# A change to a kernel

A Trainium2 kernel in raw Bass for eight cores. Each change is traced through the code before it is run; then its result is given, and at the end why.

## The inputs

From the reference program:

~~~python
kernel_name = 'mk_seq_preln_d1_jaxref_1024_51de8e'
def setup_inputs(seed: int = 0):
    np.random.seed(seed)
    _w = jnp.asarray
    def _L0_attn_setup():
        import jax, jax.numpy as jnp
        import numpy as np
        B, T, D = (1, 2048, 1024)
        H = 16
        HD = D // H
        WINDOW = 128
        NEG = -10000000000.0
        def _mask(t):
            i = jnp.arange(t)[:, None]
            j = jnp.arange(t)[None, :]
            return ((j <= i) & (j >= i - WINDOW)).astype(jnp.float32)
        def _genetic_fitness(g):
            t = g.shape[2]
            dot = jnp.einsum('bhid,bhjd->bhij', g, g)
            nrm = jnp.linalg.norm(g, axis=-1)
            corr = dot / (nrm[..., :, None] * nrm[..., None, :] + 1e-08)
            corr = jnp.nan_to_num(corr, nan=0.0, posinf=1.0, neginf=-1.0)
            m = _mask(t)[None, None]
            corr = corr * m
            corr = (corr + 1.0) / 2.0
            gene_means = jnp.mean(corr, axis=3)
            denom = gene_means + 0.5
            sum_inv = jnp.sum(1.0 / denom, axis=2, keepdims=True)
            gene_fitness = 1.0 / (denom * sum_inv)
            weighted = corr * gene_fitness[..., None]
            masked = weighted * m + (1.0 - m) * NEG
            return jax.nn.softmax(masked, axis=-1)
        key = jax.random.key(seed)
        ks = jax.random.split(key, 7)
        s = 1.0 / np.sqrt(D)
        return {'x': jax.random.normal(ks[0], (B, T, D), jnp.float32), 'Wg': jax.random.normal(ks[1], (D, D), jnp.float32) * s, 'bg': jax.random.normal(ks[2], (D,), jnp.float32) * 0.01, 'Wv': jax.random.normal(ks[3], (D, D), jnp.float32) * s, 'bv': jax.random.normal(ks[4], (D,), jnp.float32) * 0.01, 'Wo': jax.random.normal(ks[5], (D, D), jnp.float32) * s, 'bo': jax.random.normal(ks[6], (D,), jnp.float32) * 0.01}
    _L0_attn_in = _L0_attn_setup()
    def _L0_ffn_setup():
        import jax, jax.numpy as jnp
        import numpy as np
        import math
        BETA = 0.9
        THRESHOLD = 1.0
        NUM_STEPS = 5
        ALPHA = 2.0
        @jax.custom_vjp
        def spike_fn(u):
            return (u > 0).astype(u.dtype)
        def _spike_fwd(u):
            return (spike_fn(u), u)
        def _spike_bwd(u, g):
            s = jnp.pi / 2.0 * ALPHA * u
            return (g * (ALPHA / 2.0) / (1.0 + s * s),)
        spike_fn.defvjp(_spike_fwd, _spike_bwd)
        key = jax.random.key(seed)
        k1, k2, k3 = jax.random.split(key, 3)
        n_embd = 1024
        x = jax.random.normal(k1, (4, 2048, n_embd), dtype=jnp.float32)
        W_fc = jax.random.normal(k2, (4 * n_embd, n_embd), dtype=jnp.float32) / math.sqrt(n_embd)
        W_proj = jax.random.normal(k3, (n_embd, 4 * n_embd), dtype=jnp.float32) / math.sqrt(4 * n_embd)
        return {'x': x, 'W_fc': W_fc, 'W_proj': W_proj}
    _L0_ffn_in = _L0_ffn_setup()
    _d = {
        "L0_attn_x": _L0_attn_in["x"],
        "L0_attn_Wg": _L0_attn_in["Wg"],
        "L0_attn_bg": _L0_attn_in["bg"],
        "L0_attn_Wv": _L0_attn_in["Wv"],
        "L0_attn_bv": _L0_attn_in["bv"],
        "L0_attn_Wo": _L0_attn_in["Wo"],
        "L0_attn_bo": _L0_attn_in["bo"],
        "L0_ffn_W_fc": _L0_ffn_in["W_fc"],
        "L0_ffn_W_proj": _L0_ffn_in["W_proj"],
    }
    _x0 = _d["L0_attn_x"]
    _d["L0_attn_x"] = jax.random.normal(jax.random.fold_in(jax.random.key(seed), 1), (8, 2048, 1024), dtype=_x0.dtype)
    del _x0
    return _d
~~~

## The kernel

This version passes the check below. Parts that the changes do not touch are left out, as marked.

~~~python
import contextlib
import numpy as np
import ml_dtypes
import concourse.bass as bass
import concourse.mybir as mybir
F32 = mybir.dt.float32
BF16 = mybir.dt.bfloat16
AF = mybir.ActivationFunctionType
ALU = mybir.AluOpType
AX = mybir.AxisListType.X
T, D, H, HD, FF = 2048, 1024, 16, 64, 4096
NT = T // 128
NC = D // 128
NF = FF // 128
BLK = 12288
NX = 7
ND = 32
BETA, THRESHOLD, NUM_STEPS = 0.9, 1.0, 5
CONST_VALS = [0.0, 1.0, 1e-8, 1e-5]
def spike_count(y):
    one, beta = np.float32(THRESHOLD), np.float32(BETA)
    mem, n = np.float32(0.0), 0
    for _ in range(NUM_STEPS):
        reset = np.float32(1.0) if mem - one > 0 else np.float32(0.0)
        mem = np.float32(np.float32(np.float32(beta * mem) + y) - reset * one)
        n += 1 if mem - one > 0 else 0
    return n
def spike_thresholds():
    found = []
    for k in range(1, NUM_STEPS + 1):
        lo, hi = 0, int(np.float32(4.0).view(np.int32))
        while hi - lo > 1:
            mid = (lo + hi) // 2
            if spike_count(np.int32(mid).view(np.float32)) >= k:
                hi = mid
            else:
                lo = mid
        found.append(float(np.int32(lo).view(np.float32)))
    return found
def build_core():
    nc = bass.Bass("TRN2", target_bir_lowering=False)
    xin = nc.dram_tensor("xin", [T, D], F32, kind="ExternalInput")
    wgT = nc.dram_tensor("wgT", [D, D], F32, kind="ExternalInput")
    wvT = nc.dram_tensor("wvT", [D, D], F32, kind="ExternalInput")
    woT = nc.dram_tensor("woT", [D, D], F32, kind="ExternalInput")
    wfcT = nc.dram_tensor("wfcT", [D, FF], F32, kind="ExternalInput")
    wprojT = nc.dram_tensor("wprojT", [FF, D], F32, kind="ExternalInput")
    bgo = nc.dram_tensor("bgo", [2, D], F32, kind="ExternalInput")
    bvp = nc.dram_tensor("bvp", [128, NC], F32, kind="ExternalInput")
    identb = nc.dram_tensor("identb", [128, 128], BF16, kind="ExternalInput")
    onesf = nc.dram_tensor("onesf", [128, 128], F32, kind="ExternalInput")
    onesb = nc.dram_tensor("onesb", [128, 64], BF16, kind="ExternalInput")
    w64 = nc.dram_tensor("w64", [128, 128], BF16, kind="ExternalInput")
    band = nc.dram_tensor("band", [128, 1024], BF16, kind="ExternalInput")
    constsI = nc.dram_tensor("constsI", [128, 4], F32, kind="ExternalInput")
    out = nc.dram_tensor("out", [T, D], F32, kind="ExternalOutput")
    x2d = nc.dram_tensor("x2d", [T, D], F32)
    xtd = nc.dram_tensor("xtd", [NT, 128, D], BF16)
    es = contextlib.ExitStack()
    def sem(name):
        return es.enter_context(nc.semaphore("sem_" + name))
    KB = 1024
    base = (nc.sbuf_base + 63) // 64 * 64
    def at(name, off, n, dt):
        return nc.alloc_sbuf_tensor_at(name, [128, n], dt, offset=base + off)
# ... lines 66 to 72 left out
    ssq = at("ssq", o + 256, 32, F32)
    rq = at("rq", o + 384, 32, F32)
# ... lines 75 to 83 left out
    band_sb = at("band_sb", o + 2784, 1024, BF16)
    w64_sb = at("w64_sb", 4864, 128, BF16)
    bandm = at("bandm", 5120, 256, BF16)
# ... lines 87 to 89 left out
    bgB = at("bgB", o + 2 * KB, 1024, F32)
# ... lines 91 to 99 left out
    wv_sb = at("wv_sb", o + 16 * KB, 8192, BF16)
    wfcA = at("wfcA", o, 4 * 4096, BF16)
    o += 32 * KB
    R1 = at("R1", o, 4 * BLK, BF16)
    wfcB = at("wfcB", o, 4 * 4096, BF16)
    bo_sb = at("bo_sb", o + 2 * (3 * BLK + 8192 + 2048), 1024, F32)
    wpA = at("wpA", o + 32 * KB, 8 * 1024, BF16)
    wpB = at("wpB", o + 48 * KB, 12 * 1024, BF16)
    hA = at("hA", o + 72 * KB, 24 * 512, BF16)
    o += 96 * KB
    w = o
    xa = [at(f"xa{i}", w + 4 * KB * i, 1024, F32) for i in range(2)]
    w += 8 * KB
    xn = [at(f"xn{i}", w + 2 * KB * i, 1024, BF16) for i in range(2)]
    w += 4 * KB
    xnT = [at(f"xnT{i if i < 2 else i + 2}", w + 2 * KB * i, 1024, BF16) for i in range(5)]
    xnT = xnT[:2] + xnTc + xnT[2:]
    w += 10 * KB
    g_sb = [at(f"g{i}", w + 4 * KB * i, 1024, F32) for i in range(2)]
    w += 8 * KB
    gsq = at("gsq", w, 1024, F32)
    w += 4 * KB
    ghat = [at(f"ghat{i}", w + 2 * KB * i, 1024, BF16) for i in range(3)]
    w += 6 * KB
    prod = at("prod", w, 1024, F32)
# ... lines 125 to 148 left out
    psT = [esb.enter_context(nc.psum_tensor(f"psT{i}", [128, 1024], BF16)) for i in range(2)]
    esb.close()
    ps = es.enter_context(nc.psum_tensor("ps", [128, 4096], F32))
    def bank(k, n=1):
        return ps[:, 512 * k:512 * (k + n)]
    SB = [6, 2]
    FB = [6, 7, 2, 3]
    YB = [4, 0]
    s_con, s_cst, s_bg, s_bo = sem("con"), sem("cst"), sem("bg"), sem("bo")
    s_bd = sem("bd")
    s_bm, s_bb = sem("bm"), sem("bb")
    s_wg = [sem("wg0"), sem("wg1")]
    s_wv = [sem("wv0"), sem("wv1")]
    s_wo, s_wfc = sem("wo"), sem("wfc")
    s_wp = [sem(f"wp{i}") for i in range(4)]
    s_x = [sem("x0"), sem("x1")]
    s_bn, s_mv, s_lv, s_rs, s_xn = sem("bn"), sem("mv"), sem("lv"), sem("rs"), sem("xn")
    s_trx, s_xT = sem("trx"), sem("xT")
    s_G, s_g, s_sq, s_ssq = sem("G"), sem("g"), sem("sq"), sem("ssq")
    s_nm, s_id, s_bs, s_li = sem("nm"), sem("id"), sem("bs"), sem("li")
    s_lq, s_rq, s_gh = sem("lq"), sem("rq"), sem("gh")
    s_W, s_pw, s_ge, s_inv = sem("W"), sem("pw"), sem("ge"), sem("inv")
    s_g2 = sem("g2")
    s_tg = [sem(f"tg{i}") for i in range(3)]
    s_tg2 = [sem(f"tg2{i}") for i in range(2)]
    s_V, s_vev, s_bvr = sem("V"), sem("vev"), sem("bvr")
    s_Vh, s_vh = sem("Vh"), sem("vh")
    s_is, s_sm, s_scl, s_cm, s_cv = sem("is"), sem("sm"), sem("scl"), sem("cm"), sem("cv")
# ... lines 177 to 192 left out
    CST = [(onesb_sb, onesb), (bvp_sb, bvp), (w64_sb, w64)]
    N_CST = 16 * (1 + len(CST))
    TH = spike_thresholds()
    def gT(t, c, r0, n=1):
        a = BLK * (t // 4) + 512 * c + 128 * (t % 4)
        return R1[r0:r0 + 64, a:a + 128 * n]
    def g2T(t, c, r0, n=1):
        a = BLK * (t // 4) + 4096 + 512 * c + 128 * (t % 4)
        return R1[r0:r0 + 64, a:a + 128 * n]
    def turned(t, second):
        a = BLK * (t // 4) + (4096 if second else 0)
        return R1[:, a:a + 4096].rearrange("p (c q) -> p c q", c=NC)[
            :, :, 128 * (t % 4):128 * (t % 4) + 128]
    def vtile(t):
        a = BLK * (t // 4) + 8192 + 1024 * (t % 4)
        return R1[:, a:a + 1024]
    def by_head(tensor, off, row):
        return bass.AP(tensor, off, [[row, 128], [1, H], [0, HD]])
    def heads(ap):
        return ap.rearrange("p (h d) -> p h d", h=H)
    def wfc(k, f):
        src, kk = (wfcA, k) if k < 4 else (wfcB, k - 4)
        return src[:, 4096 * kk + 128 * f:4096 * kk + 128 * f + 128]
    def wproj(f, nh):
        for src, f0, f1 in ((wpA, 0, 8), (wpB, 8, 20), (wpC, 20, 28), (wpD, 28, 32)):
            if f0 <= f < f1:
                return src[:, 1024 * (f - f0) + 512 * nh:1024 * (f - f0) + 512 * nh + 512]
    def hid(f):
        return hA[:, 512 * f:512 * f + 512] if f < 24 else hB[:, 512 * (f - 24):512 * (f - 23)]
    def scores(u):
        ap = bank(SB[u % 2], 2).rearrange("p (a k) -> p a k", a=2)
        return ap[:, :, 128:512] if u < 8 else ap
    def shares(tensor, u):
        ap = tensor[:].rearrange("p (a k) -> p a k", a=2)
        return ap[:, :, 128:512] if u < 8 else ap
    def gene_bank(t, nh):
        return 1 if (t, nh) == (1, 0) else 2 + nh
    def gene_count(t, nh):
        return {(0, 0): 1, (1, 0): 2, (0, 1): 3}.get((t, nh), 2 * t + nh + 1)
    def value_bank(v):
        return 4 if v < NT - 3 else 0
    def values_at(t):
        if t < 10:
            return [(v, nh) for v, nh in ((t - 4, 1), (t - 3, 0)) if v >= 0]
        return [(6, 1)] if t == 10 else [(t - 4, 0), (t - 4, 1)]
    def wait_turned(engine, t, second):
        if second:
            engine.wait_ge(s_tg2[t % 2], 16 * (t // 2 + 1))
        else:
            engine.wait_ge(s_tg[t % 3], 16 * (t // 3 + 1))
    NB = 2 * (NT - 1) + 9 + 1
    def o_chunk(d):
        return d - 5 if 0 <= d - 5 < 2 * NT else None
    def x2_chunk(d):
        return d - 6 if 0 <= d - 6 < 2 * NT else None
    def at_step(d, first):
        return (d - first) // 2 if d >= first and (d - first) % 2 == 0 and \
            (d - first) // 2 < NT else None
    def early_f(d):
        return [2 * (d - ND), 2 * (d - ND) + 1] if d >= ND else []
    N_EARLY = 2 * (NB - ND)
    def sync_program(sp):
        sp.dma_start(out=xa[0][:], in_=xin[0:128, :]).then_inc(s_x[0], 16)
        sp.dma_start(out=con_sb[:], in_=constsI[:]).then_inc(s_con, 16)
        sp.dma_start(out=ident_sb[:], in_=identb[:]).then_inc(s_id, 16)
        sp.dma_start(out=bgB[0:1, :], in_=bgo[0:1, :]).then_inc(s_bg, 16)
        sp.dma_start(out=onesf_sb[:], in_=onesf[:]).then_inc(s_bg, 16)
        sp.dma_start(out=xa[1][:], in_=xin[128:256, :]).then_inc(s_x[1], 16)
        sp.wait_ge(s_wg[1], 16)
        sp.wait_ge(s_xn, 1)
        sp.dma_start(out=xa[0][:], in_=xin[256:384, :]).then_inc(s_x[0], 16)
        sp.dma_start(out=band_sb[:, 0:256], in_=band[:, 0:256]).then_inc(s_bd, 16)
        for t in range(1, NT + 2):
            if t + 2 < NT:
                sp.wait_ge(s_xn, t + 1)
                sp.dma_start(out=xa[t % 2][:], in_=xin[128 * (t + 2):128 * (t + 3), :]
                             ).then_inc(s_x[t % 2], 16)
            if t == 6:
                sp.dma_start(out=band_sb[:, 256:1024], in_=band[:, 256:1024]).then_inc(s_cst, 16)
                for dst, src in CST:
                    sp.dma_start(out=dst[:], in_=src[:]).then_inc(s_cst, 16)
            if t == 8:
                sp.dma_start(out=bo_sb[:], in_=bass.AP(bgo, D, [[0, 128], [1, D]])
# ... lines 276 to 287 left out
        sp.dma_start_transpose(out=turned(NT - 1, True), in_=gh2[(NT - 1) % 2][:]
                               ).then_inc(s_tg2[(NT - 1) % 2], 16)
        def load_xr(tt):
            if tt >= 2:
                sp.wait_ge(s_x2, 2 * tt - 2)
            sp.dma_start(out=xr[tt % 2][:], in_=xin[128 * tt:128 * (tt + 1), :]
                         ).then_inc(s_xr[tt % 2], 16)
        def load_xT2(b):
            for i in range(2):
                sp.wait_ge(s_xst[i], 16 * 2 * b)
            if b >= 2:
                sp.wait_ge(s_F, NF * (b - 1))
            sp.dma_start(out=xT2[b % 2][:].rearrange("p (t k) -> p t k", t=4),
                         in_=xtd[4 * b:4 * b + 4, :, :].rearrange("t p k -> p t k")
                         ).then_inc(s_xT2[b], 16)
        def load_x2r(tt):
            if tt >= 2:
                sp.wait_ge(s_o, 2 * tt - 2)
            sp.wait_ge(s_x2st[tt % 2], 16 * (tt // 2 + 1))
            sp.dma_start(out=x2r[tt % 2][:], in_=x2d[128 * tt:128 * (tt + 1), :]
                         ).then_inc(s_x2r[tt % 2], 16)
        def store_xt(tt):
            sp.wait_ge(s_xt2, tt + 1)
            sp.dma_start(out=xtd[tt, :, :], in_=xt2[tt % 2][:]).then_inc(s_xst[tt % 2], 16)
# ... lines 312 to 346 left out
    def gpsimd_program(gp):
        def load_cols(dst, src, nh, s):
            gp.dma_start(out=dst[:].rearrange("p (c d) -> p c d", c=NC)[:, :, 512 * nh:512 * nh + 512],
                         in_=src[:].rearrange("(c p) d -> p c d", p=128)[:, :, 512 * nh:512 * nh + 512]
                         ).then_inc(s, 16)
        for nh in range(2):
            load_cols(wg_sb, wgT, nh, s_wg[nh])
        gp.wait_ge(s_wg[1], 16)
        gp.wait_ge(s_bd, 16)
        gp.wait_ge(s_x[0], 32)
        gp.wait_ge(s_x[1], 32)
        load_cols(wv_sb, wvT, 0, s_wv[0])
        gp.wait_ge(s_x[0], 48)
        load_cols(wv_sb, wvT, 1, s_wv[1])
        def load_wfc(k):
            dst = wfcA[:, 4096 * k:4096 * (k + 1)] if k < 4 else wfcB[:, 4096 * (k - 4):4096 * (k - 3)]
            gp.dma_start(out=dst, in_=wfcT[128 * k:128 * (k + 1), :]).then_inc(s_wfc, 16)
        for t in range(NT):
            if t == NT - 1:
                gp.wait_ge(s_G, 2 * NT)
                load_wfc(0)
                load_wfc(1)
            if 4 <= t < 12:
                c = t - 4
                gp.dma_start(out=wo_sb[:, 1024 * c:1024 * c + 1024],
                             in_=woT[128 * c:128 * c + 128, :]).then_inc(s_wo, 16)
            gp.wait_ge(s_inv, t + 1)
            gp.wait_ge(s_gh, min(t + 2, NT))
            if t >= 2:
                wait_turned(gp, t - 2, True)
            gp.tensor_tensor(heads(gh2[t % 2][:]), heads(ghat[t % 3][:]),
                             by_head(inv_sb, H * t, 256), ALU.mult).then_inc(s_g2, 1)
# ... lines 379 to 391 left out
        def load_wproj(dst, f0, f1, s):
            gp.dma_start(out=dst[:].rearrange("p (j d) -> p j d", d=1024),
                         in_=wprojT[128 * f0:128 * f1, :].rearrange("(j p) d -> p j d", p=128)
                         ).then_inc(s, 16)
# ... lines 396 to 401 left out
    def tensor_program(te):
        def turn(dst, src):
            for c in range(NC):
                mm = te.transpose(dst[:, 128 * c:128 * c + 128], src[:, 128 * c:128 * c + 128],
                                  ident_sb[:])
            return mm
        def turn_x(t):
            te.wait_ge(s_xn, t + 1)
            if t > 0:
                te.wait_ge(s_xT, t)
            turn(psT[0], xn[t % 2]).then_inc(s_trx, 1)
        def values(v, halves=(0, 1)):
            for nh in halves:
                if v == 0 and nh == 0:
                    te.wait_ge(s_bb, 1)
                elif 0 < v < NT - 3:
                    te.wait_ge(s_vev, 2 * v - 1 + nh)
                elif v == NT - 3 and nh == 0:
                    te.wait_ge(s_cv, 2)
                elif v == NT - 2:
                    te.wait_ge(s_vev, 2 * NT - 5 + nh)
                elif v == NT - 1:
                    te.wait_ge(s_vh, nh + 1)
                if v == 0:
                    te.wait_ge(s_wv[nh], 16)
                for k in range(NC):
                    mm = te.matmul(bank(value_bank(v) + nh), xnT[v % NX][:, 128 * k:128 * k + 128],
                                   wv_sb[:, 1024 * k + 512 * nh:1024 * k + 512 * nh + 512],
                                   start=(k == 0), stop=(k == NC - 1))
                mm.then_inc(s_Vh if v >= NT - 2 else s_V, 1)
        def genes(t, nh):
            if nh == 0:
                te.wait_ge(s_xT, t + 1)
            if t == 0:
                te.wait_ge(s_wg[nh], 16)
            elif t > 1 or nh == 1:
                te.wait_ge(s_g, 2 * t - 1 + nh if t > 1 else 2)
            for k in range(NC):
                mm = te.matmul(bank(gene_bank(t, nh)), xnT[t % NX][:, 128 * k:128 * k + 128],
                               wg_sb[:, 1024 * k + 512 * nh:1024 * k + 512 * nh + 512],
                               start=(k == 0), stop=(k == NC - 1))
            mm.then_inc(s_G, 1)
        def window(q):
            te.wait_ge(s_gh, q + 1)
            if q == 0:
                te.wait_ge(s_bs, 1)
            for nh in range(2):
                if q > 0:
                    te.wait_ge(s_pw, 2 * q - 1 + nh)
                    te.matmul(bank(6 + nh), bandm[:, 0:128],
                              ghat[(q - 1) % 3][:, 512 * nh:512 * nh + 512],
                              start=True, stop=False)
                te.matmul(bank(6 + nh), bandm[:, 128:256],
                          ghat[q % 3][:, 512 * nh:512 * nh + 512],
                          start=(q == 0), stop=True).then_inc(s_W, 1)
# ... lines 457 to 459 left out
        for nh in range(2):
# ... lines 461 to 463 left out
        def constant_row(nh):
            if nh == 0:
                te.wait_ge(s_xT, NT)
                te.wait_ge(s_bvr, 1)
                te.wait_ge(s_wo, 16 * NC)
            for c in range(NC):
                mm = te.matmul(bank(nh), bvrep[:, 128 * c:128 * c + 128],
                               wo_sb[:, 1024 * c + 512 * nh:1024 * c + 512 * nh + 512],
                               start=(c == 0), stop=(c == NC - 1))
            mm.then_inc(s_cm, 1)
        genes(0, 0)
        turn_x(1)
        genes(1, 0)
        genes(0, 1)
        genes(1, 1)
        window(0)
        turn_x(2)
        for t in range(2, NT):
            genes(t, 0)
            genes(t, 1)
            if t + 1 < NT:
                turn_x(t + 1)
            window(t - 1)
            for v, nh in values_at(t):
                values(v, (nh,))
        constant_row(0)
        constant_row(1)
        window(NT - 1)
        values(NT - 4)
        te.wait_ge(s_inv, NT)
        te.matmul(ps[:, 512 * 6:512 * 6 + 256], onesf_sb[:], inv_sb[:],
                  start=True, stop=True).then_inc(s_is, 1)
        values(NT - 3, (0,))
        def score(u):
            g, p = u // 8, u % 8
            qa, b0 = 2 * g, SB[u % 2]
            if g % 2 == 0:
                te.wait_ge(s_scl, 8 * (g // 2) + p + 1)
            if p == 0:
                for t in range(qa, qa + 2):
                    wait_turned(te, t, False)
                    wait_turned(te, t, True)
            if u == 0:
                te.wait_ge(s_sm, 1)
            if u == 1:
                te.wait_ge(s_g, 2 * NT)
            if u >= 2:
                te.wait_ge(s_e, u - 1)
            if qa > 0:
                for a in range(2):
                    te.matmul(bank(b0 + a)[:, 0:128], gT(qa - 1, p, 64 * a), g2T(qa, p, 64 * a),
                              start=True, stop=True)
            for a in range(2):
                te.matmul(bank(b0 + a)[:, 128:384], gT(qa, p, 64 * a), g2T(qa, p, 64 * a, 2),
                          start=True, stop=True)
            for a in range(2):
                mm = te.matmul(bank(b0 + a)[:, 384:512], gT(qa + 1, p, 64 * a),
                               g2T(qa + 1, p, 64 * a), start=True, stop=True)
            mm.then_inc(s_S, 1)
# ... lines 523 to 528 left out
                def lhs(t, a):
                    if what == "ones":
                        return onesb_sb[:]
                    return vtile(t)[:, 128 * p + 64 * a:128 * p + 64 * a + 64]
# ... lines 533 to 567 left out
        def second_matrix(b):
            for tti in range(4):
                tt = 4 * b + tti
                y0 = YB[tt % 2]
                if tt == 0:
                    te.wait_ge(s_pv, ND)
                    te.wait_ge(s_ln, ND)
                if tt == 1:
                    te.wait_ge(s_x2, 2 * NT)
                    te.wait_ge(s_xt2, NT)
                if tt >= 2:
                    te.wait_ge(s_y, 2 * tt - 2)
                order = [(f, nh) for f in range(NF) for nh in range(2)]
                if tt == NT - 1:
                    order = [(f, nh) for nh in range(2) for f in range(NF)]
                for f, nh in order:
                    if tti == 0 and nh == 0:
                        te.wait_ge(s_h, NF * b + f + 1)
                    if tt == 0 and nh == 0 and f in (0, 8, 20, 28):
                        te.wait_ge(s_wp[(0, 8, 20, 28).index(f)], 16)
                    mm = te.matmul(bank(y0 + nh), hid(f)[:, 128 * tti:128 * tti + 128],
                                   wproj(f, nh), start=(f == 0), stop=(f == NF - 1))
                    if f == NF - 1:
                        mm.then_inc(s_pj, 1)
        score(0)
        score(1)
        values(NT - 3, (1,))
        for d in range(NB):
            oc = o_chunk(d)
            if oc is not None:
# ... lines 598 to 622 left out
            if d < ND:
                if 2 * d + 3 < 2 * ND:
                    score(2 * d + 3)
                if d < 4:
                    values(NT - 2 + d // 2, (d % 2,))
                te.wait_ge(s_m, 2 * d + 2)
                if d > 0:
                    te.wait_ge(s_ln, d)
                else:
                    te.wait_ge(s_vev, 2 * NT - 6)
                if d == 1:
                    te.wait_ge(s_vev, 2 * NT - 4)
# ... lines 635 to 644 left out
            second_matrix(b)
    def vector_program(ve):
        def stats(t):
            src = xa[t % 2]
            ve.wait_ge(s_x[t % 2], 16 * (t // 2 + 1))
            if t >= 2:
                ve.wait_ge(s_mv, t - 1)
            for i in range(2):
                ve.bn_stats(st6[t % 2][:, 6 * i:6 * i + 6], src[:, 512 * i:512 * i + 512]
                            ).then_inc(s_bn, 1)
            ve.wait_ge(s_bn, 2 * t + 2)
            ve.bn_aggr(mv[:, 2 * (t % 4):2 * (t % 4) + 2], st6[t % 2][:]).then_inc(s_mv, 1)
        def shift(t):
            m = mv[:, 2 * (t % 4):2 * (t % 4) + 1]
            ve.wait_ge(s_rs, t + 1)
            ve.scalar_tensor_tensor(m, m, -1.0, rstd[:, t % 4:t % 4 + 1], ALU.mult, ALU.mult
                                    ).then_inc(s_nm, 1)
        stats(0)
        shift(0)
        stats(1)
        shift(1)
        def summed(q):
            ve.wait_ge(s_pw, 2 * q + 2)
            if q >= 2:
                ve.wait_ge(s_inv, q - 1)
            ve.tensor_reduce(gene[:, 16 * (q % 2):16 * (q % 2) + 16], heads(prod[:]), AX, ALU.add
                             ).then_inc(s_ge, 1)
        ve.wait_ge(s_bb, 1)
        for t in range(NT + 1):
            if t > 0 and t + 2 < NT:
                stats(t + 2)
            if t == 1:
                shift(2)
            if t < NT:
                for nh in range(2):
                    ve.wait_ge(s_G, gene_count(t, nh))
                    if t >= 2:
                        ve.wait_ge(s_sq, t - 1)
                    ve.tensor_tensor(g_sb[t % 2][:, 512 * nh:512 * nh + 512],
                                     bank(gene_bank(t, nh)),
                                     bgB[:, 512 * nh:512 * nh + 512], ALU.add).then_inc(s_g, 1)
            if t > 0 and t + 2 < NT:
                shift(t + 2)
            if t >= 1:
                q = t - 1
                for nh in range(2):
                    ve.wait_ge(s_W, 2 * q + nh + 1)
                    if q == NT - 1:
                        ve.wait_ge(s_ge, q)
                    ve.tensor_tensor(prod[:, 512 * nh:512 * nh + 512], bank(6 + nh),
                                     ghat[q % 3][:, 512 * nh:512 * nh + 512], ALU.mult
                                     ).then_inc(s_pw, 1)
            if t < NT:
                ve.wait_ge(s_sq, t + 1)
                ve.tensor_reduce(ssq[:, 16 * (t % 2):16 * (t % 2) + 16], heads(gsq[:]), AX, ALU.add
                                 ).then_inc(s_ssq, 1)
            if t >= 1 and t != NT - 1:
                summed(t - 1)
            if t < NT:
                ve.wait_ge(s_rq, t + 1)
                if t >= 3:
                    ve.wait_ge(s_W, 2 * (t - 1))
                    ve.wait_ge(s_g2, t - 2)
                    wait_turned(ve, t - 3, False)
                ve.tensor_tensor(heads(ghat[t % 3][:]), heads(g_sb[t % 2][:]),
                                 by_head(rq, 16 * (t % 2), 32), ALU.mult).then_inc(s_gh, 1)
            if t == NT - 1:
                summed(t - 1)
            if t == 0:
                ve.wait_ge(s_bd, 16)
                ve.tensor_scalar(bandm[:], band_sb[:, 0:256], 1.0 / (2 * T), None, ALU.mult
                                 ).then_inc(s_bs, 1)
                stats(2)
            if t == NT - 5:
                ve.wait_ge(s_cst, N_CST)
                ve.tensor_copy(bvrep[:].rearrange("p (c q) -> p c q", c=NC),
# ... lines 721 to 723 left out
        for nh in range(2):
            ve.wait_ge(s_cm, nh + 1)
            if nh == 0:
                ve.wait_ge(s_V, 2 * NT - 10)
            ve.tensor_tensor(cvec[:, 512 * nh:512 * nh + 512], bank(nh),
                             bo_sb[:, 512 * nh:512 * nh + 512], ALU.add).then_inc(s_cv, 1)
        ve.wait_ge(s_is, 1)
        ve.tensor_reduce(isum[:], ps[:, 512 * 6:512 * 6 + 256].rearrange("p (t h) -> p h t", h=H),
                         AX, ALU.add).then_inc(s_sm, 1)
        ve.wait_ge(s_sm, 1)
        ve.reciprocal(irec[:], isum[:]).then_inc(s_sm, 1)
# ... lines 735 to 740 left out
        def scaled(u):
            g, p = u // 8, u % 8
            if g % 2 == 0 and u < 2 * ND:
                if p == 0:
                    for t in range(2 * g, 2 * g + 4):
                        wait_turned(ve, t, False)
                a = BLK * (g // 2) + 512 * p
                ve.tensor_scalar(R1[:, a:a + 512], R1[:, a:a + 512], scale2[:, p:p + 1], None,
                                 ALU.mult).then_inc(s_scl, 1)
        for u in range(4):
            scaled(u)
        def masked(u):
            ve.wait_ge(s_e, u + 1)
            e = shares(e_sb[u % 4], u)
            ve.tensor_tensor(e, e, shares(band_sb, u), ALU.mult).then_inc(s_m, 1)
        def squared(F):
            b, f = F // NF, F % NF
            ve.wait_ge(s_r, F + 1)
            if f == 0 and b > 0:
                ve.wait_ge(s_pj, 8 * b)
            ve.tensor_tensor(hid(f), frb[F % 3][:], frb[F % 3][:], ALU.mult).then_inc(s_h, 1)
# ... lines 762 to 853 left out
    def scalar_program(sc):
        sc.wait_ge(s_con, 16)
        def rstd_of(t, s_in, s_mid, s_done):
            sc.wait_ge(s_in, t + 1)
            sc.activation(lnv[:, t % 4:t % 4 + 1], mv[:, 2 * (t % 4) + 1:2 * (t % 4) + 2], AF.Ln,
                          bias=1e-5).then_inc(s_mid, 1)
            sc.wait_ge(s_mid, t + 1)
            sc.activation(rstd[:, t % 4:t % 4 + 1], lnv[:, t % 4:t % 4 + 1], AF.Exp, scale=-0.5
                          ).then_inc(s_done, 1)
        def out_x(t):
            sc.wait_ge(s_trx, t + 1)
            if t >= NX:
                sc.wait_ge(s_V, 2 * (t - NX + 1))
            sc.activation(xnT[t % NX][:], psT[0][:], AF.Identity).then_inc(s_xT, 1)
        def out_v(v, nh):
            sc.wait_ge(s_V, 2 * v + nh + 1)
            sc.activation(vtile(v)[:, 512 * nh:512 * nh + 512], bank(value_bank(v) + nh),
                          AF.Identity).then_inc(s_vev, 1)
        def normed(t):
            sc.wait_ge(s_nm, t + 1)
            if t >= 2:
                sc.wait_ge(s_trx, t - 1)
            sc.activation(xn[t % 2][:], xa[t % 2][:], AF.Identity,
                          bias=mv[:, 2 * (t % 4):2 * (t % 4) + 1], scale=rstd[:, t % 4:t % 4 + 1]
                          ).then_inc(s_xn, 1)
        rstd_of(0, s_mv, s_lv, s_rs)
        normed(0)
# ... lines 881 to 885 left out
        def unit(t):
            sc.wait_ge(s_ssq, t + 1)
            sc.activation(lnq[:], ssq[:, 16 * (t % 2):16 * (t % 2) + 16], AF.Ln, bias=1e-8
                          ).then_inc(s_lq, 1)
            sc.wait_ge(s_lq, t + 1)
            sc.activation(rq[:, 16 * (t % 2):16 * (t % 2) + 16], lnq[:], AF.Exp, scale=-0.5
                          ).then_inc(s_rq, 1)
        def inverse(q):
            ln = lni[:, 16 * (q % 2):16 * (q % 2) + 16]
            sc.wait_ge(s_ge, q + 1)
            sc.activation(ln, gene[:, 16 * (q % 2):16 * (q % 2) + 16], AF.Ln, bias=1.0
                          ).then_inc(s_li, 1)
            sc.wait_ge(s_li, q + 1)
            sc.activation(inv_sb[:, H * q:H * (q + 1)], ln, AF.Exp, scale=-1.0
                          ).then_inc(s_inv, 1)
        for t in range(NT):
            if t > 0 and t + 2 < NT:
                rstd_of(t + 2, s_mv, s_lv, s_rs)
            if t + 1 < NT and t != 1:
                out_x(t + 1)
            sc.wait_ge(s_g, 2 * t + 2)
            if t > 0:
                sc.wait_ge(s_ssq, t)
            sc.activation(gsq[:], g_sb[t % 2][:], AF.Square).then_inc(s_sq, 1)
            if t == 1:
                out_x(2)
            if t > 0 and t + 2 < NT:
                normed(t + 2)
            unit(t)
            if t == 0:
                rstd_of(2, s_mv, s_lv, s_rs)
                normed(2)
            else:
                inverse(t - 1)
            for v, nh in values_at(t):
                out_v(v, nh)
        inverse(NT - 1)
        out_v(NT - 4, 0)
        out_v(NT - 4, 1)
        def exps(u):
            sc.wait_ge(s_S, u + 1)
            if u == 0:
                sc.wait_ge(s_xn, NT)
            if u >= 4:
                sc.wait_ge(s_PV, u // 2 - 1)
            sc.activation(shares(e_sb[u % 4], u), scores(u), AF.Exp).then_inc(s_e, 1)
        def relu(F):
            sc.wait_ge(s_F, F + 1)
            if F >= 3:
                sc.wait_ge(s_h, F - 2)
            sc.activation(frb[F % 3][:], bank(FB[F % 4]), AF.Relu).then_inc(s_r, 1)
        for d in range(NB):
            if d < ND:
                exps(2 * d)
                exps(2 * d + 1)
            if d == 0:
                out_v(NT - 3, 0)
                out_v(NT - 3, 1)
            if 0 < d <= ND:
                q = d - 1
                sc.wait_ge(s_den, q + 1)
# ... lines 947 to 981 left out
def prep_inputs(xb, Wg, bg, Wv, bv, Wo, bo, W_fc, W_proj):
# ... lines 983 to 986 left out
    band = np.concatenate([i <= j, i >= j], axis=1).astype(f32)
    return {
# ... lines 989 to 1000 left out
        "band": np.tile(band, (1, 4)).astype(bf),
        "constsI": np.tile(np.array([CONST_VALS], dtype=f32), (128, 1)),
# ... lines 1003 to 1021 left out
~~~

## The check

Each version is built for the chip and then run in the instruction-level simulator with its race detector on. The run must end, and the outputs must be finite and agree with the reference within bounds. A version can fail by a data race, a semaphore race, a deadlock, NaN or inf, wrong values, a read of memory that it has not written, or a refusal by the build. The simulator fills memory that was never written with NaN and refuses most reads of bytes that still belong to an earlier tile.

## Change 1, to the kernel above

~~~diff
--- before.py
+++ after.py
@@ -103,6 +103,7 @@
     R1 = at("R1", o, 4 * BLK, BF16)
     wfcB = at("wfcB", o, 4 * 4096, BF16)
     bo_sb = at("bo_sb", o + 2 * (3 * BLK + 8192 + 2048), 1024, F32)
+    xe = [at(f"xe{i}", o + 2 * 3 * BLK + 4 * KB * i, 1024, F32) for i in range(4)]
     wpA = at("wpA", o + 32 * KB, 8 * 1024, BF16)
     wpB = at("wpB", o + 48 * KB, 12 * 1024, BF16)
     hA = at("hA", o + 72 * KB, 24 * 512, BF16)
@@ -162,6 +163,7 @@
     s_wo, s_wfc = sem("wo"), sem("wfc")
     s_wp = [sem(f"wp{i}") for i in range(4)]
     s_x = [sem("x0"), sem("x1")]
+    s_xe = [sem(f"xe{i}") for i in range(4)]
     s_bn, s_mv, s_lv, s_rs, s_xn = sem("bn"), sem("mv"), sem("lv"), sem("rs"), sem("xn")
     s_trx, s_xT = sem("trx"), sem("xT")
     s_G, s_g, s_sq, s_ssq = sem("G"), sem("g"), sem("sq"), sem("ssq")
@@ -225,16 +227,27 @@
     def shares(tensor, u):
         ap = tensor[:].rearrange("p (a k) -> p a k", a=2)
         return ap[:, :, 128:512] if u < 8 else ap
+    def x_tile(t):
+        return xe[t - 2] if 2 <= t < 6 else xa[t % 2]
+    def wait_x(engine, t):
+        if 2 <= t < 6:
+            engine.wait_ge(s_xe[t - 2], 16)
+        else:
+            engine.wait_ge(s_x[t % 2], 16 * (t // 2 + 1 if t < 2 else t // 2 - 1))
     def gene_bank(t, nh):
-        return 1 if (t, nh) == (1, 0) else 2 + nh
+        return (1, 4)[nh] if t == 1 else 2 + nh
     def gene_count(t, nh):
         return {(0, 0): 1, (1, 0): 2, (0, 1): 3}.get((t, nh), 2 * t + nh + 1)
-    def value_bank(v):
-        return 4 if v < NT - 3 else 0
+    V_ORDER = [(v, 0) for v in range(4)] + [(v, 1) for v in range(4)] + \
+        [(v, nh) for v in range(4, NT - 3) for nh in range(2)]
+    V_BEHIND = [0, 0, 0, 2, 3, 2, 1, 2, 2, 1, 2, 2, 1, 2, 2, 2]
+    V_UNTIL = [sum(V_BEHIND[:t + 1]) for t in range(NT)]
     def values_at(t):
-        if t < 10:
-            return [(v, nh) for v, nh in ((t - 4, 1), (t - 3, 0)) if v >= 0]
-        return [(6, 1)] if t == 10 else [(t - 4, 0), (t - 4, 1)]
+        return range(V_UNTIL[t] - V_BEHIND[t], V_UNTIL[t])
+    def v_done(v):
+        return V_ORDER.index((v, 1)) + 1
+    def value_bank(i):
+        return 4 + i % 2
     def wait_turned(engine, t, second):
         if second:
             engine.wait_ge(s_tg2[t % 2], 16 * (t // 2 + 1))
@@ -258,15 +271,21 @@
         sp.dma_start(out=bgB[0:1, :], in_=bgo[0:1, :]).then_inc(s_bg, 16)
         sp.dma_start(out=onesf_sb[:], in_=onesf[:]).then_inc(s_bg, 16)
         sp.dma_start(out=xa[1][:], in_=xin[128:256, :]).then_inc(s_x[1], 16)
+        sp.wait_ge(s_wg[0], 16)
+        sp.dma_start(out=xe[0][:], in_=xin[256:384, :]).then_inc(s_xe[0], 16)
+        sp.dma_start(out=band_sb[:, 0:256], in_=band[:, 0:256]).then_inc(s_bd, 16)
         sp.wait_ge(s_wg[1], 16)
-        sp.wait_ge(s_xn, 1)
-        sp.dma_start(out=xa[0][:], in_=xin[256:384, :]).then_inc(s_x[0], 16)
-        sp.dma_start(out=band_sb[:, 0:256], in_=band[:, 0:256]).then_inc(s_bd, 16)
-        for t in range(1, NT + 2):
-            if t + 2 < NT:
-                sp.wait_ge(s_xn, t + 1)
-                sp.dma_start(out=xa[t % 2][:], in_=xin[128 * (t + 2):128 * (t + 3), :]
-                             ).then_inc(s_x[t % 2], 16)
+        sp.dma_start(out=xe[1][:], in_=xin[384:512, :]).then_inc(s_xe[1], 16)
+        def load_x(t):
+            sp.wait_ge(s_xn, t - 1)
+            sp.dma_start(out=x_tile(t)[:], in_=xin[128 * t:128 * (t + 1), :]
+                         ).then_inc(s_xe[t - 2] if t < 6 else s_x[t % 2], 16)
+        load_x(4)
+        for t in range(2, NT + 2):
+            if t < 5:
+                load_x(t + 3)
+            elif 5 < t < NT - 2:
+                load_x(t + 2)
             if t == 6:
                 sp.dma_start(out=band_sb[:, 256:1024], in_=band[:, 256:1024]).then_inc(s_cst, 16)
                 for dst, src in CST:
@@ -352,11 +371,10 @@
         for nh in range(2):
             load_cols(wg_sb, wgT, nh, s_wg[nh])
         gp.wait_ge(s_wg[1], 16)
+        load_cols(wv_sb, wvT, 0, s_wv[0])
         gp.wait_ge(s_bd, 16)
-        gp.wait_ge(s_x[0], 32)
-        gp.wait_ge(s_x[1], 32)
-        load_cols(wv_sb, wvT, 0, s_wv[0])
-        gp.wait_ge(s_x[0], 48)
+        wait_x(gp, 3)
+        wait_x(gp, 4)
         load_cols(wv_sb, wvT, 1, s_wv[1])
         def load_wfc(k):
             dst = wfcA[:, 4096 * k:4096 * (k + 1)] if k < 4 else wfcB[:, 4096 * (k - 4):4096 * (k - 3)]
@@ -366,8 +384,8 @@
                 gp.wait_ge(s_G, 2 * NT)
                 load_wfc(0)
                 load_wfc(1)
-            if 4 <= t < 12:
-                c = t - 4
+            if 5 <= t < 13:
+                c = t - 5
                 gp.dma_start(out=wo_sb[:, 1024 * c:1024 * c + 1024],
                              in_=woT[128 * c:128 * c + 128, :]).then_inc(s_wo, 16)
             gp.wait_ge(s_inv, t + 1)
@@ -410,32 +428,40 @@
             if t > 0:
                 te.wait_ge(s_xT, t)
             turn(psT[0], xn[t % 2]).then_inc(s_trx, 1)
-        def values(v, halves=(0, 1)):
-            for nh in halves:
-                if v == 0 and nh == 0:
-                    te.wait_ge(s_bb, 1)
-                elif 0 < v < NT - 3:
-                    te.wait_ge(s_vev, 2 * v - 1 + nh)
-                elif v == NT - 3 and nh == 0:
-                    te.wait_ge(s_cv, 2)
-                elif v == NT - 2:
-                    te.wait_ge(s_vev, 2 * NT - 5 + nh)
-                elif v == NT - 1:
-                    te.wait_ge(s_vh, nh + 1)
-                if v == 0:
-                    te.wait_ge(s_wv[nh], 16)
-                for k in range(NC):
-                    mm = te.matmul(bank(value_bank(v) + nh), xnT[v % NX][:, 128 * k:128 * k + 128],
-                                   wv_sb[:, 1024 * k + 512 * nh:1024 * k + 512 * nh + 512],
-                                   start=(k == 0), stop=(k == NC - 1))
-                mm.then_inc(s_Vh if v >= NT - 2 else s_V, 1)
+        def value_half(v, nh, at_bank):
+            for k in range(NC):
+                mm = te.matmul(bank(at_bank), xnT[v % NX][:, 128 * k:128 * k + 128],
+                               wv_sb[:, 1024 * k + 512 * nh:1024 * k + 512 * nh + 512],
+                               start=(k == 0), stop=(k == NC - 1))
+            return mm
+        def values(i):
+            v, nh = V_ORDER[i]
+            if v == 0:
+                te.wait_ge(s_wv[nh], 16)
+            if i == 0:
+                te.wait_ge(s_g, 4)
+            if i >= 2:
+                te.wait_ge(s_vev, i - 1)
+            value_half(v, nh, value_bank(i)).then_inc(s_V, 1)
+        def last_values(v, nh):
+            if v == NT - 3 and nh == 0:
+                te.wait_ge(s_cv, 2)
+            elif v == NT - 2:
+                te.wait_ge(s_vev, 2 * NT - 5 + nh)
+            elif v == NT - 1:
+                te.wait_ge(s_vh, nh + 1)
+            value_half(v, nh, nh).then_inc(s_Vh if v >= NT - 2 else s_V, 1)
         def genes(t, nh):
             if nh == 0:
                 te.wait_ge(s_xT, t + 1)
             if t == 0:
                 te.wait_ge(s_wg[nh], 16)
-            elif t > 1 or nh == 1:
-                te.wait_ge(s_g, 2 * t - 1 + nh if t > 1 else 2)
+            elif (t, nh) == (1, 1):
+                te.wait_ge(s_bb, 1)
+            elif t == 2:
+                te.wait_ge(s_g, (1, 3)[nh])
+            elif t > 2:
+                te.wait_ge(s_g, 2 * t - 1 + nh)
             for k in range(NC):
                 mm = te.matmul(bank(gene_bank(t, nh)), xnT[t % NX][:, 128 * k:128 * k + 128],
                                wg_sb[:, 1024 * k + 512 * nh:1024 * k + 512 * nh + 512],
@@ -475,25 +501,49 @@
         turn_x(1)
         genes(1, 0)
         genes(0, 1)
+        turn_x(2)
         genes(1, 1)
+        genes(2, 0)
+        genes(2, 1)
+        turn_x(3)
         window(0)
-        turn_x(2)
-        for t in range(2, NT):
+        genes(3, 0)
+        genes(3, 1)
+        values(0)
+        window(1)
+        turn_x(4)
+        values(1)
+        genes(4, 0)
+        genes(4, 1)
+        window(2)
+        values(2)
+        values(3)
+        turn_x(5)
+        values(4)
+        genes(5, 0)
+        genes(5, 1)
+        window(3)
+        turn_x(6)
+        for i in values_at(5):
+            values(i)
+        window(4)
+        for t in range(6, NT):
             genes(t, 0)
             genes(t, 1)
             if t + 1 < NT:
                 turn_x(t + 1)
             window(t - 1)
-            for v, nh in values_at(t):
-                values(v, (nh,))
+            for i in values_at(t):
+                values(i)
         constant_row(0)
         constant_row(1)
         window(NT - 1)
-        values(NT - 4)
+        values(2 * (NT - 4))
+        values(2 * (NT - 4) + 1)
         te.wait_ge(s_inv, NT)
         te.matmul(ps[:, 512 * 6:512 * 6 + 256], onesf_sb[:], inv_sb[:],
                   start=True, stop=True).then_inc(s_is, 1)
-        values(NT - 3, (0,))
+        last_values(NT - 3, 0)
         def score(u):
             g, p = u // 8, u % 8
             qa, b0 = 2 * g, SB[u % 2]
@@ -591,7 +641,7 @@
                         mm.then_inc(s_pj, 1)
         score(0)
         score(1)
-        values(NT - 3, (1,))
+        last_values(NT - 3, 1)
         for d in range(NB):
             oc = o_chunk(d)
             if oc is not None:
@@ -624,7 +674,7 @@
                 if 2 * d + 3 < 2 * ND:
                     score(2 * d + 3)
                 if d < 4:
-                    values(NT - 2 + d // 2, (d % 2,))
+                    last_values(NT - 2 + d // 2, d % 2)
                 te.wait_ge(s_m, 2 * d + 2)
                 if d > 0:
                     te.wait_ge(s_ln, d)
@@ -645,8 +695,8 @@
             second_matrix(b)
     def vector_program(ve):
         def stats(t):
-            src = xa[t % 2]
-            ve.wait_ge(s_x[t % 2], 16 * (t // 2 + 1))
+            src = x_tile(t)
+            wait_x(ve, t)
             if t >= 2:
                 ve.wait_ge(s_mv, t - 1)
             for i in range(2):
@@ -663,6 +713,32 @@
         shift(0)
         stats(1)
         shift(1)
+        def added(t, nh):
+            ve.wait_ge(s_G, gene_count(t, nh))
+            if t >= 2:
+                ve.wait_ge(s_sq, t - 1)
+                ve.wait_ge(s_gh, t - 1)
+            ve.tensor_tensor(g_sb[t % 2][:, 512 * nh:512 * nh + 512], bank(gene_bank(t, nh)),
+                             bgB[:, 512 * nh:512 * nh + 512], ALU.add).then_inc(s_g, 1)
+        def lengths(t):
+            ve.wait_ge(s_sq, t + 1)
+            ve.tensor_reduce(ssq[:, 16 * (t % 2):16 * (t % 2) + 16], heads(gsq[:]), AX, ALU.add
+                             ).then_inc(s_ssq, 1)
+        def unit_genes(t):
+            ve.wait_ge(s_rq, t + 1)
+            if t >= 3:
+                ve.wait_ge(s_W, 2 * (t - 1))
+                ve.wait_ge(s_g2, t - 2)
+                wait_turned(ve, t - 3, False)
+            ve.tensor_tensor(heads(ghat[t % 3][:]), heads(g_sb[t % 2][:]),
+                             by_head(rq, 16 * (t % 2), 32), ALU.mult).then_inc(s_gh, 1)
+        def products(q):
+            for nh in range(2):
+                ve.wait_ge(s_W, 2 * q + nh + 1)
+                ve.wait_ge(s_ge, q)
+                ve.tensor_tensor(prod[:, 512 * nh:512 * nh + 512], bank(6 + nh),
+                                 ghat[q % 3][:, 512 * nh:512 * nh + 512], ALU.mult
+                                 ).then_inc(s_pw, 1)
         def summed(q):
             ve.wait_ge(s_pw, 2 * q + 2)
             if q >= 2:
@@ -670,51 +746,58 @@
             ve.tensor_reduce(gene[:, 16 * (q % 2):16 * (q % 2) + 16], heads(prod[:]), AX, ALU.add
                              ).then_inc(s_ge, 1)
         ve.wait_ge(s_bb, 1)
-        for t in range(NT + 1):
-            if t > 0 and t + 2 < NT:
+        added(0, 0)
+        stats(2)
+        added(1, 0)
+        shift(2)
+        added(0, 1)
+        stats(3)
+        added(1, 1)
+        shift(3)
+        lengths(0)
+        ve.wait_ge(s_bd, 16)
+        ve.tensor_scalar(bandm[:], band_sb[:, 0:256], 1.0 / (2 * T), None, ALU.mult
+                         ).then_inc(s_bs, 1)
+        unit_genes(0)
+        added(2, 0)
+        added(2, 1)
+        lengths(1)
+        stats(4)
+        products(0)
+        shift(4)
+        unit_genes(1)
+        added(3, 0)
+        added(3, 1)
+        lengths(2)
+        summed(0)
+        products(1)
+        unit_genes(2)
+        stats(5)
+        summed(1)
+        shift(5)
+        products(2)
+        lengths(3)
+        added(4, 0)
+        added(4, 1)
+        summed(2)
+        unit_genes(3)
+        for t in range(4, NT + 1):
+            if t + 2 < NT:
                 stats(t + 2)
-            if t == 1:
-                shift(2)
+            if 4 < t < NT:
+                added(t, 0)
+                added(t, 1)
+            if t + 2 < NT:
+                shift(t + 2)
+            products(t - 1)
             if t < NT:
-                for nh in range(2):
-                    ve.wait_ge(s_G, gene_count(t, nh))
-                    if t >= 2:
-                        ve.wait_ge(s_sq, t - 1)
-                    ve.tensor_tensor(g_sb[t % 2][:, 512 * nh:512 * nh + 512],
-                                     bank(gene_bank(t, nh)),
-                                     bgB[:, 512 * nh:512 * nh + 512], ALU.add).then_inc(s_g, 1)
-            if t > 0 and t + 2 < NT:
-                shift(t + 2)
-            if t >= 1:
-                q = t - 1
-                for nh in range(2):
-                    ve.wait_ge(s_W, 2 * q + nh + 1)
-                    if q == NT - 1:
-                        ve.wait_ge(s_ge, q)
-                    ve.tensor_tensor(prod[:, 512 * nh:512 * nh + 512], bank(6 + nh),
-                                     ghat[q % 3][:, 512 * nh:512 * nh + 512], ALU.mult
-                                     ).then_inc(s_pw, 1)
-            if t < NT:
-                ve.wait_ge(s_sq, t + 1)
-                ve.tensor_reduce(ssq[:, 16 * (t % 2):16 * (t % 2) + 16], heads(gsq[:]), AX, ALU.add
-                                 ).then_inc(s_ssq, 1)
-            if t >= 1 and t != NT - 1:
+                lengths(t)
+            if t != NT - 1:
                 summed(t - 1)
             if t < NT:
-                ve.wait_ge(s_rq, t + 1)
-                if t >= 3:
-                    ve.wait_ge(s_W, 2 * (t - 1))
-                    ve.wait_ge(s_g2, t - 2)
-                    wait_turned(ve, t - 3, False)
-                ve.tensor_tensor(heads(ghat[t % 3][:]), heads(g_sb[t % 2][:]),
-                                 by_head(rq, 16 * (t % 2), 32), ALU.mult).then_inc(s_gh, 1)
+                unit_genes(t)
             if t == NT - 1:
                 summed(t - 1)
-            if t == 0:
-                ve.wait_ge(s_bd, 16)
-                ve.tensor_scalar(bandm[:], band_sb[:, 0:256], 1.0 / (2 * T), None, ALU.mult
-                                 ).then_inc(s_bs, 1)
-                stats(2)
             if t == NT - 5:
                 ve.wait_ge(s_cst, N_CST)
                 ve.tensor_copy(bvrep[:].rearrange("p (c q) -> p c q", c=NC),
@@ -724,7 +807,7 @@
         for nh in range(2):
             ve.wait_ge(s_cm, nh + 1)
             if nh == 0:
-                ve.wait_ge(s_V, 2 * NT - 10)
+                ve.wait_ge(s_V, v_done(NT - 5))
             ve.tensor_tensor(cvec[:, 512 * nh:512 * nh + 512], bank(nh),
                              bo_sb[:, 512 * nh:512 * nh + 512], ALU.add).then_inc(s_cv, 1)
         ve.wait_ge(s_is, 1)
@@ -863,17 +946,18 @@
         def out_x(t):
             sc.wait_ge(s_trx, t + 1)
             if t >= NX:
-                sc.wait_ge(s_V, 2 * (t - NX + 1))
+                sc.wait_ge(s_V, v_done(t - NX))
             sc.activation(xnT[t % NX][:], psT[0][:], AF.Identity).then_inc(s_xT, 1)
-        def out_v(v, nh):
-            sc.wait_ge(s_V, 2 * v + nh + 1)
-            sc.activation(vtile(v)[:, 512 * nh:512 * nh + 512], bank(value_bank(v) + nh),
+        def out_v(i):
+            v, nh = V_ORDER[i]
+            sc.wait_ge(s_V, i + 1)
+            sc.activation(vtile(v)[:, 512 * nh:512 * nh + 512], bank(value_bank(i)),
                           AF.Identity).then_inc(s_vev, 1)
         def normed(t):
             sc.wait_ge(s_nm, t + 1)
             if t >= 2:
                 sc.wait_ge(s_trx, t - 1)
-            sc.activation(xn[t % 2][:], xa[t % 2][:], AF.Identity,
+            sc.activation(xn[t % 2][:], x_tile(t)[:], AF.Identity,
                           bias=mv[:, 2 * (t % 4):2 * (t % 4) + 1], scale=rstd[:, t % 4:t % 4 + 1]
                           ).then_inc(s_xn, 1)
         rstd_of(0, s_mv, s_lv, s_rs)
@@ -898,30 +982,64 @@
             sc.wait_ge(s_li, q + 1)
             sc.activation(inv_sb[:, H * q:H * (q + 1)], ln, AF.Exp, scale=-1.0
                           ).then_inc(s_inv, 1)
-        for t in range(NT):
-            if t > 0 and t + 2 < NT:
-                rstd_of(t + 2, s_mv, s_lv, s_rs)
-            if t + 1 < NT and t != 1:
-                out_x(t + 1)
-            sc.wait_ge(s_g, 2 * t + 2)
+        def squares(t):
+            sc.wait_ge(s_g, 4 if t == 1 else 2 * t + 2 if t else 3)
             if t > 0:
                 sc.wait_ge(s_ssq, t)
             sc.activation(gsq[:], g_sb[t % 2][:], AF.Square).then_inc(s_sq, 1)
-            if t == 1:
-                out_x(2)
-            if t > 0 and t + 2 < NT:
+        out_x(1)
+        rstd_of(2, s_mv, s_lv, s_rs)
+        normed(2)
+        out_x(2)
+        squares(0)
+        rstd_of(3, s_mv, s_lv, s_rs)
+        normed(3)
+        unit(0)
+        squares(1)
+        out_x(3)
+        unit(1)
+        squares(2)
+        rstd_of(4, s_mv, s_lv, s_rs)
+        normed(4)
+        out_v(0)
+        out_x(4)
+        unit(2)
+        squares(3)
+        out_v(1)
+        inverse(0)
+        rstd_of(5, s_mv, s_lv, s_rs)
+        inverse(1)
+        normed(5)
+        out_v(2)
+        out_v(3)
+        out_x(5)
+        unit(3)
+        squares(4)
+        inverse(2)
+        rstd_of(6, s_mv, s_lv, s_rs)
+        out_v(4)
+        normed(6)
+        unit(4)
+        inverse(3)
+        for t in range(5, NT):
+            if t + 2 < NT:
+                rstd_of(t + 2, s_mv, s_lv, s_rs)
+            if t + 1 < NT:
+                out_x(t + 1)
+            squares(t)
+            if t + 2 < NT:
                 normed(t + 2)
             unit(t)
-            if t == 0:
-                rstd_of(2, s_mv, s_lv, s_rs)
-                normed(2)
-            else:
-                inverse(t - 1)
-            for v, nh in values_at(t):
-                out_v(v, nh)
+            inverse(t - 1)
+            for i in values_at(t):
+                out_v(i)
         inverse(NT - 1)
-        out_v(NT - 4, 0)
-        out_v(NT - 4, 1)
+        out_v(2 * (NT - 4))
+        out_v(2 * (NT - 4) + 1)
+        def last_v(nh):
+            sc.wait_ge(s_V, 2 * (NT - 3) + nh + 1)
+            sc.activation(vtile(NT - 3)[:, 512 * nh:512 * nh + 512], bank(nh), AF.Identity
+                          ).then_inc(s_vev, 1)
         def exps(u):
             sc.wait_ge(s_S, u + 1)
             if u == 0:
@@ -939,8 +1057,8 @@
                 exps(2 * d)
                 exps(2 * d + 1)
             if d == 0:
-                out_v(NT - 3, 0)
-                out_v(NT - 3, 1)
+                last_v(0)
+                last_v(1)
             if 0 < d <= ND:
                 q = d - 1
                 sc.wait_ge(s_den, q + 1)
~~~

### Trace

1. Hunks in order.
 - Memory and helpers: adds `xe[0..3]` (4 KiB each) inside `R1`, `s_xe[0..3]`, `x_tile` and `wait_x`. `gene_bank` puts tile 1 on banks 1 and 4. `V_ORDER` numbers the value halves, and `value_bank` alternates banks 4 and 5.
 - sync: tiles 2 and 3 are loaded after `s_wg`, and `load_x` carries tiles 4 to 15. The loop starts at t=2.
 - gpsimd: `wv_sb` half 0 loads earlier, `wait_x(3)` and `wait_x(4)` precede half 1, and `wo_sb` loads move to t=5..12.
 - tensor: `values(i)`, `last_values`, new waits in `genes`, and the first tiles are unrolled by hand.
 - vector: `added`, `lengths`, `unit_genes`, `products`, unrolled through tile 3.
 - scalar: `squares`, `out_v(i)`, `last_v`, unrolled through tile 4.

2. Does `xe` hit live bytes? It starts at `2 * 3 * BLK` = 73728 bytes and is 16384 bytes long, so it covers bf16 elements 0..8191 of block 3. Those are `turned(12..15)`. `vtile(12..15)` starts at element 8192, and `bo_sb` starts at element 10240. The transpose of tile 12 needs `ghat` 12, long after `normed(5)`, the last reader of `xe[3]`; that `ghat` descends through `s_xT` and `s_g` from later `normed` calls. `hA`, on the same bytes, is written in the feed-forward part. Closed.

3. Load counts. `s_x[0]`: tile 0 gives 16, tile 6 gives 32, tile 8 gives 48. `wait_x` asks 16*(6//2-1)=32 and 16*(8//2-1)=48. `s_x[1]`: tile 1 gives 16, tile 7 gives 32. `load_x` covers 4, then 5, 6, 7 at t=2, 3, 4, then 8..15 at t=6..13. Tile 6 overwrites `xa[0]` after `s_xn`>=5, and tile 8 waits `s_xn`>=7, so `normed(6)` is done. Each `s_xe` has one DMA, waited at the full 16.

4. Could `bn_aggr` overwrite an `mv` slot still read by `normed`? `stats(4)` writes slot 0. Its data come from `load_x(4)`, which waited `s_xn`>=3. `stats(5)` inherits 4, `stats(6)` 5 and `stats(8)` 7, so `normed(t-4)` is finished each time. `st6` is guarded by `s_mv`>=t-1.

5. The sync loop no longer runs t=1. Its transpose lines are left out. Sixteen trips t=2..17 plus the printed final second transpose of tile 15 fit an index of t-2 for the first transposes, but the lines are not visible. This is carried as an unseen point.

6. Gene banks. Tensor order gives `s_G` (0,0)=1, (1,0)=2, (0,1)=3, (1,1)=4, then 5, 6; `gene_count(1,1)`=4 agrees. Vector adds in the same order, so `s_g` has equal numbers. `genes(2,0)` reuses bank 2 after `s_g`>=1; `genes(2,1)` reuses bank 3 after 3; `genes(3,0)` waits 5 and `genes(3,1)` waits 6. Is bank 4 free for `genes(1,1)`? It waits `s_bb`, which formerly guarded the first value matmul on bank 4. The setup matmuls are left out. `values(0)` on bank 4 waits `s_g`>=4, after `added(1,1)`. `values(1)` on bank 5 comes after the same `s_bb` wait in program order.

7. Value halves. `V_ORDER` has 8+18=26 entries and index 2v+nh from v=4. `V_BEHIND` sums to 0,0,0,2,5,7,8,10,12,13,15,17,18,20,22,24. By hand the tensor issues 0..4 before `values_at(5)`=5,6, and scalar does the same. Entries 24 and 25 follow the loop. `values(i)` waits `s_vev`>=i-1, which is `out_v(i-2)`, the last reader of that bank. Entry 4, (0,1), waits `s_wv[1]`. `last_v` waits 27 and 28, matching increments after 26. `last_values(14,·)` waits `s_vev` 27 and 28 on banks 0 and 1.

8. `xnT` slots: `out_x(7)` waits `v_done(0)`=5, `out_x(10)` waits `v_done(3)`=8, `out_x(15)` waits `v_done(8)`=18. Could scalar block itself? At trip 14 it has drained `V_UNTIL[13]`=20 halves. At trip 6 it has drained 7 against 5 needed. Trip 12 needs 14 and has 17. No stall. Genes of the old tile precede those values on TensorE, whose matmuls the Trainium skill's TensorE page says complete in program order.

9. Small buffers. `added(t)` waits `s_sq`>=t-1 and `s_gh`>=t-1, so both readers of `g_sb[t%2]` are done. `squares(0)` waits `s_g`>=3, covering (0,1). `lnq` is rewritten by `unit(t)` after `lengths(t)`, which vector issues after `unit_genes(t-1)` waited `s_rq`>=t; this holds for t=1, 2, 3, 4. `rq` is rewritten by `unit(2)` only after `added(2)` waited for `unit_genes(0)`. `products(q)` waits `s_ge`>=q before rewriting `prod`; `summed(q)` waits `s_inv`>=q-1 for `gene`. `unit_genes(3)` waits `s_W`>=4, `s_g2`>=1 and the first transpose.

10. Deadlock walk. Vector `added(1,0)` needs `genes(1,0)`, hence `out_x(1)`, scalar's first item. `shift(2)` needs `rstd_of(2)`, fed by `stats(2)`. `added(1,1)` needs `turn_x(2)`, hence `normed(2)` from `shift(2)`. `shift(3)` needs `squares(0)` with `s_g` 3, already reached. `unit_genes(0)` needs `unit(0)` after `normed(3)`. `products(0)` needs `turn_x(3)` and `window(0)`, both free. `shift(4)` needs `squares(2)` with `s_g`=6, already issued. `products(1)` needs `values(0)` and `window(1)` with `s_pw` 2. `unit_genes(2)` needs `out_x(4)`, after `turn_x(4)`, whose `normed(4)` uses `shift(4)`. `shift(5)` needs `squares(3)` and `inverse(0)`, fed by `added(3,1)` and `summed(0)`.

11. Continuing: `products(2)` needs `values(1)`, `genes(4,·)`. `unit_genes(3)` needs `unit(3)`, after `inverse(1)`, `out_v(3)` and `out_x(5)`; `values(3)` needs `s_vev` 2, given by `out_v(1)`. At t=4 `products(3)` needs `values(4)`, whose `wv_sb` half waits only tiles 3 and 4. At t=5 `products(4)` needs `turn_x(6)`, after `normed(6)`, then values 5 and 6 with `s_vev`>=5, given by `out_v(4)`. Vector t=15 takes `unit_genes(15)` before `summed(14)`; `products(15)` follows with `s_ge`>=15. `stats(9)` at t=7 needs `load_x(9)`, which waits `s_xn`>=8; sync's earlier transposes can need only genes already made. No cycle.

12. Other places. `s_ge`>=0 is a wait for zero. The cvec wait is `v_done(11)`=24; those halves precede `constant_row` on TensorE. All eight `wo_sb` chunks are issued by t=12, and `s_wo` 128 is reached. The earlier `wv_sb` load drops only x-tile waits, and its neighbours in memory are partly left out.

13. Forecast: no fault follows from the printed lines. The riskiest new access is `genes(1,1)` on bank 4, closed by `te.wait_ge(s_bb, 1)` and then by `s_g`>=4 ahead of `values(0)`. What remains is the unseen sync transposes and setup matmuls. A pass is expected.

Verdict before the run: it passes the check (chance of passing: 85 in 100).

### Result

The version passed the check. It also gave the right result on a Trainium2 chip.

## Why change 1 passed

A near version deadlocked:

~~~text
DeadlockException: Deadlock detected!
simulate(): machine quiescent with 5 timeline(s) still parked — deadlock:
  Core 0: ACT waits for PE, PE waits for ACT.
  Core 0: ACT is stuck at I-7556 (EventSemaphore, just before kernel.py:950): sem_trx (Sem128) is 6 and must be >= 7. PE I-819 (Matmult, kernel.py:423) would add 1, but comes 9 instructions after I-810, where PE is stuck; 9 more instructions would add to it.
  Core 0: PE is stuck at I-810 (EventSemaphore, just before kernel.py:423): sem_xn (Sem127) is 6 and must be >= 7. ACT I-7560 (Activation, kernel.py:960) would add 1, but comes 4 instructions after I-7556, where ACT is stuck; 9 more instructions would add to it.
[cut]
~~~

From that version to this one:

~~~diff
--- before.py
+++ after.py
@@ -1019,5 +1019,4 @@
         rstd_of(6, s_mv, s_lv, s_rs)
         out_v(4)
-        out_x(6)
         normed(6)
         unit(4)
@@ -1026,5 +1025,5 @@
             if t + 2 < NT:
                 rstd_of(t + 2, s_mv, s_lv, s_rs)
-            if t > 5 and t + 1 < NT:
+            if t + 1 < NT:
                 out_x(t + 1)
             squares(t)
~~~

The easiest break is in the hand-unrolled ACT order. `turn_x(6)` on PE waits `te.wait_ge(s_xn, t + 1)`, that is 7, and only `normed(6)` brings `s_xn` to 7. `out_x(6)` waits `sc.wait_ge(s_trx, t + 1)`, also 7, which only `turn_x(6)` supplies. So ACT must issue `normed(6)` before `out_x(6)`. This version does: the unrolled part ends `out_v(4)`, `normed(6)`, `unit(4)`, `inverse(3)`. `out_x(6)` then comes in trip t=5 under `if t + 1 < NT:`. `normed(6)` itself needs `s_nm` 7 and `s_trx` 5, both reached without `out_x(6)`.

The near version put `out_x(6)` ahead of `normed(6)` and skipped it in trip 5 with `t > 5`. Its message is exactly that cycle. ACT I-7556 has `sem_trx` 6 and needs 7, from PE I-819. PE I-810 has `sem_xn` 6 and needs 7, from ACT I-7560, four instructions after the stuck one. Four is the activation of `out_x(6)`, the two waits of `normed(6)` and its own activation. PE's nine are one further wait and eight transposes.

The deciding rule comes from the code and the message: two queues that each block on an increment placed behind the other's block never move. The chip result is a pass for this version; no chip result is given for the near version.

The trace in hindsight. The forecast was right. Steps 10 and 11 decided it. Step 11 puts "`turn_x(6)`, after `normed(6)`" but never places `out_x(6)`, whose position after `normed(6)` on ACT is what the near version lacks; the cycle search therefore closed with its tightest point only half tested. Step 12 is false where it says the earlier `wv_sb` load "drops only x-tile waits": it also moves ahead of `gp.wait_ge(s_bd, 16)`. Step 11 is likewise wrong that the `wv_sb` half of `values(4)` "waits only tiles 3 and 4": half 1 also stands behind `gp.wait_ge(s_wg[1], 16)` and `gp.wait_ge(s_bd, 16)`, which close no cycle, because sync issues the `s_bd` load after waiting only for `s_wg[0]`. Step 5 and the end of step 11 rest on left-out sync lines, and step 6 on left-out setup matmuls ahead of `s_bb`. The passing run shows no deadlock from the sync order and no reported race on bank 4 or in the `wv_sb` bytes. The other counts, among them 5, 8 and 18 for `v_done` and 27 and 28 for `last_v`, recount correctly.

To carry over. When a software-pipelined loop is unrolled by hand over several engines, check for every tile that each engine's producing step (`normed(t)`) stands before its own step that waits for the other engine's answer (`out_x(t)`), above all where the unrolled part meets the loop.
